# A change to a kernel

A Trainium2 kernel in Tile for eight cores. Each change is traced through the code before it is run; then its result is given, and at the end why.

## The inputs

From the reference program:

~~~python
kernel_name = 'mk_xattn_ffn_d1_seqx_r4_57e658'
~~~

The reference program's inputs, by name, type and shape, before any split over the cores:

~~~text
x: bfloat16 [4, 512, 256]
ctx_1024: bfloat16 [4, 1601, 256]
L0_xattn_Wq: bfloat16 [256, 256]
L0_xattn_bq: bfloat16 [256]
L0_xattn_Wk: bfloat16 [256, 256]
L0_xattn_bk: bfloat16 [256]
L0_xattn_Wv: bfloat16 [256, 256]
L0_xattn_bv: bfloat16 [256]
L0_xattn_Wo: bfloat16 [256, 256]
L0_xattn_bo: bfloat16 [256]
L0_ffn_gate_w: bfloat16 [8, 256]
L0_ffn_w_up: bfloat16 [8, 768, 256]
L0_ffn_w_down: bfloat16 [8, 256, 384]
L0_ffn_sg_gate: bfloat16 [384, 256]
L0_ffn_sg_up: bfloat16 [384, 256]
L0_ffn_sg_down: bfloat16 [256, 384]
~~~

## The kernel

This version passes the check below.

~~~python
from concourse import bass, mybir
from concourse.masks import make_identity
F32 = mybir.dt.float32
BF = mybir.dt.bfloat16
I32 = mybir.dt.int32
ACTF = mybir.ActivationFunctionType
ALU = mybir.AluOpType
def input_shard_spec():
    b = ("core_a", "core_b")
    return {"x": (b, None, None), "ctx_1024": (b, None, None)}
def kernel(tc, ins, outs):
    nc = tc.nc
    out = outs[0]
    x_d = ins["x"]
    ctx_d = ins["ctx_1024"]
    import contextlib
    with contextlib.ExitStack() as st:
        cst = st.enter_context(tc.sbuf_pool(name="cst", bufs=1))
        wk = st.enter_context(tc.sbuf_pool(name="wk", bufs=2))
        hp = st.enter_context(tc.sbuf_pool(name="hp", bufs=3))
        po = st.enter_context(tc.psum_pool(name="po", bufs=1))
        pa = contextlib.ExitStack()
        ps = pa.enter_context(tc.psum_pool(name="ps", bufs=3))
        ET = mybir.EngineType
        startup = contextlib.ExitStack()
        startup.enter_context(tc.manual_schedule(engines={ET.Pool, ET.PE, ET.DVE, ET.Activation}))
        warm = cst.tile([128, 512], BF, name="warm")
        nc.vector.memset(warm[:], 0.0)
        par_v = nc.vector.snap(nc.vector.partition_id() & 1)
        xa = cst.tile([128, 2, 2, 256], BF, name="xa")
        nc.sync.dma_start(out=xa[:], in_=x_d[0].rearrange("(t p two) d -> p t two d", t=2, p=128, two=2))
        ctxT = cst.tile([128, 2, 512], BF, name="ctxT")
        wnat = {}
        def load_w(n, eng):
            t = cst.tile([128, 2, 256], BF, name="nat" + n)
            eng.dma_start(out=t[:], in_=ins["L0_xattn_" + n].rearrange("(c p) d -> p c d", p=128))
            wnat[n] = t
        load_w("Wk", nc.sync)
        load_w("Wq", nc.sync)
        load_w("Wv", nc.sync)
        nc.sync.dma_start_transpose(out=ctxT[:], in_=ctx_d[0, 0:512, :])
        bqkv = cst.tile([128, 3, 2], BF, name="bqkv")
        bo_bc = cst.tile([128, 256], BF, name="bo_bc")
        gate_n = cst.tile([8, 256], BF, name="gate_n")
        WoT = cst.tile([128, 2, 256], BF, name="WoT")
        nc.sync.dma_start_transpose(out=WoT[:], in_=ins["L0_xattn_Wo"][:, :])
        nc.sync.dma_start(out=bo_bc[:], in_=ins["L0_xattn_bo"][None, :].to_broadcast([128, 256]))
        nc.sync.dma_start(out=gate_n[:], in_=ins["L0_ffn_gate_w"][:, :])
        def load_b(i, n):
            nc.gpsimd.dma_start(out=bqkv[:, i, :], in_=ins["L0_xattn_" + n].rearrange("(c p) -> p c", p=128))
        acw = cst.tile([128, 1], F32, name="acw")
        nc.vector.memset(acw[:], 0.0)
        nc.scalar.activation(out=acw[:], in_=acw[:], func=ACTF.Exp)
        hm = cst.tile([128, 8], F32, name="hm")
        nc.gpsimd.memset(hm[:], 1.0)
        nc.gpsimd.affine_select(out=hm[:], in_=hm[:], compare_op=ALU.is_ge, fill=0.0, base=0,
                                pattern=[[-16, 8]], channel_multiplier=1)
        nc.gpsimd.affine_select(out=hm[:], in_=hm[:], compare_op=ALU.is_ge, fill=0.0, base=15,
                                pattern=[[16, 8]], channel_multiplier=-1)
        hmB = cst.tile([128, 8, 128], BF, name="hmB")
        nc.vector.tensor_copy(out=hmB[:], in_=hm[:].unsqueeze(2).to_broadcast([128, 8, 128]))
        ident = cst.tile([128, 128], BF, name="ident")
        make_identity(nc, ident[:])
        mhalf = cst.tile([128, 2], F32, name="mhalf")
        nc.gpsimd.memset(mhalf[:], -0.5)
        load_b(0, "bk")
        load_b(1, "bq")
        M01 = cst.tile([128, 2, 64], BF, name="M01")
        nc.gpsimd.memset(M01[:], 1.0)
        nc.gpsimd.affine_select(out=M01[:], in_=M01[:], compare_op=ALU.is_ge, fill=0.0, base=0,
                                pattern=[[1, 2], [2, 64]], channel_multiplier=-1)
        PT = [cst.tile([128, 16, 256], BF, name="PT0"), cst.tile([128, 16, 512], BF, name="PT1")]
        V1 = cst.tile([128, 4, 16, 17], BF, name="V1")
        nc.vector.memset(V1[:, :, :, 16:17], 1.0)
        wg, wu, wd = [], [], []
        guT = cst.tile([128, 2, 384], BF, name="sgT")
        uuT = cst.tile([128, 2, 384], BF, name="suT")
        ddT = cst.tile([128, 3, 256], BF, name="sdT")
        nc.sync.dma_start_transpose(out=guT[:], in_=ins["L0_ffn_sg_gate"][:, :])
        nc.sync.dma_start_transpose(out=uuT[:], in_=ins["L0_ffn_sg_up"][:, :])
        nc.sync.dma_start_transpose(out=ddT[:], in_=ins["L0_ffn_sg_down"][:, :])
        wg.append(guT[:, :, :]); wu.append(uuT[:, :, :]); wd.append(ddT[:, :, :])
        upv = ins["L0_ffn_w_up"].rearrange("e r d -> (e r) d")
        dnv = ins["L0_ffn_w_down"].rearrange("e r d -> (e r) d")
        for e in range(0, 8, 2):
            upT = cst.tile([128, 2, 1536], BF, name=f"upT{e}")
            dnT = cst.tile([128, 3, 512], BF, name=f"dnT{e}")
            nc.sync.dma_start_transpose(out=upT[:], in_=upv[e * 768:(e + 2) * 768, :])
            nc.sync.dma_start_transpose(out=dnT[:], in_=dnv[e * 256:(e + 2) * 256, :])
            for k in range(2):
                wg.append(upT[:, :, k * 768:k * 768 + 384])
                wu.append(upT[:, :, k * 768 + 384:k * 768 + 768])
                wd.append(dnT[:, :, k * 256:(k + 1) * 256])
        def layernorm(src, dst, tag):
            mv = wk.tile([128, 2], F32, name="mv", tag="mv" + tag)
            st6 = wk.tile([128, 6], F32, name="st", tag="st" + tag)
            nc.vector.bn_stats(out=st6[:], in_=src)
            yield
            nc.vector.bn_aggr(out=mv[:], in_=st6[:])
            ve = wk.tile([128, 1], F32, name="ve", tag="ve" + tag)
            nc.vector.tensor_scalar(out=ve[:], in0=mv[:, 1:2], scalar1=1e-5, scalar2=None, op0=ALU.add)
            rstd = wk.tile([128, 1], F32, name="rstd", tag="rs" + tag)
            nc.gpsimd.tensor_tensor(out=rstd[:], in0=ve[:], in1=mhalf[:, 0:1], op=ALU.pow)
            yield
            nc.vector.tensor_scalar(out=dst, in0=src, scalar1=mv[:, 0:1], scalar2=rstd[:],
                                    op0=ALU.subtract, op1=ALU.mult)
            yield
        pw = ps.tile([128, 512], F32, name="pw", tag="s")
        def fill(n):
            for _ in range(n):
                nc.tensor.matmul(pw[:], warm[:, 0:128], warm[:], start=True, stop=True)
        WT = {"Wo": WoT}
        def wtrans(n, eng):
            p = ps.tile([128, 2, 256], BF, name="ptr", tag="s")
            for c in range(2):
                for o in range(2):
                    nc.tensor.transpose(p[:, c, o * 128:(o + 1) * 128], wnat[n][:, o, c * 128:(c + 1) * 128], ident[:])
            t = cst.tile([128, 2, 256], BF, name="T" + n)
            if eng is nc.scalar:
                nc.scalar.copy(out=t[:], in_=p[:])
            else:
                nc.vector.tensor_copy(out=t[:], in_=p[:])
            WT[n] = t
        KT = cst.tile([128, 2, 512], BF, name="KT")
        QTs = cst.tile([128, 2, 2, 128], BF, name="QTs")
        QTm = cst.tile([128, 2, 2, 8, 128], BF, name="QTm")
        b32 = cst.tile([128, 2, 2], F32, name="b32")
        def kproj(o):
            p = ps.tile([128, 512], F32, name="pk", tag="s")
            for c in range(2):
                nc.tensor.matmul(p[:], WT["Wk"][:, c, o * 128:(o + 1) * 128], ctxT[:, c, :], start=c == 0, stop=c == 1)
            nc.scalar.activation(out=KT[:, o, :], in_=p[:], func=ACTF.Identity, bias=b32[:, 0, o:o + 1])
        v_t = {}
        def vevac(kt2, eng):
            (eng.copy if eng is nc.scalar else eng.tensor_copy)(
                out=V1[:, 2 * kt2:2 * kt2 + 2, :, 0:16], in_=v_t[kt2][:].rearrange("p k (h d) -> p k h d", h=16))
        def vproj(kt2):
            p = (po if kt2 else ps).tile([128, 2, 256], F32, name="pv", tag="m" if kt2 else "s")
            for k in range(2):
                kt = kt2 * 2 + k
                for c in range(2):
                    nc.tensor.matmul(p[:, k, :], ctxT[:, c, kt * 128:(kt + 1) * 128], WT["Wv"][:, c, :], start=c == 0, stop=c == 1)
            v_t[kt2] = p
        xn = cst.tile([128, 2, 256], BF, name="xn")
        xnT = cst.tile([128, 2, 2, 128], BF, name="xnT")
        xsel = [xa[:, t, bass.ds(par_v, 1), :][:, 0, :] for t in range(2)]
        pq = [None, None]
        def xtrans(t):
            p = (po if t else ps).tile([128, 2, 128], BF, name="pxt", tag="m" if t else "s")
            for c in range(2):
                nc.tensor.transpose(p[:, c, :], xn[:, t, c * 128:(c + 1) * 128], ident[:])
            nc.vector.tensor_copy(out=xnT[:, t, :, :], in_=p[:])
        def qproj(t):
            pq[t] = (po if t else ps).tile([128, 2, 128], F32, name="pq", tag="m" if t else "s")
            for o in range(2):
                for c in range(2):
                    nc.tensor.matmul(pq[t][:, o, :], WT["Wq"][:, c, o * 128:(o + 1) * 128], xnT[:, t, c, :], start=c == 0, stop=c == 1)
        def qs(t, o):
            nc.vector.tensor_scalar(out=QTs[:, t, o, :], in0=pq[t][:, o, :], scalar1=b32[:, 1, o:o + 1], scalar2=0.25,
                                    op0=ALU.add, op1=ALU.mult)
        def qm(t, o, m0):
            nc.vector.tensor_tensor(out=QTm[:, t, o, m0:m0 + 4, :], in0=QTs[:, t, o, None, :].to_broadcast([128, 4, 128]),
                                    in1=hmB[:, m0:m0 + 4, :], op=ALU.mult)
        fill(4)
        pw = ps.tile([128, 512], F32, name="pw2", tag="s")
        fill(2)
        ln0 = layernorm(xsel[0], xn[:, 0, :], "a0")
        ln1 = layernorm(xsel[1], xn[:, 1, :], "a1")
        next(ln0)
        next(ln0)
        load_b(2, "bv")
        wtrans("Wk", nc.vector)
        wtrans("Wq", nc.scalar)
        next(ln0)
        next(ln1)
        wtrans("Wv", nc.scalar)
        xtrans(0)
        next(ln1)
        nc.vector.tensor_copy(out=b32[:], in_=bqkv[:, 0:2, :])
        kproj(0)
        qproj(0)
        qs(0, 0)
        qs(0, 1)
        qm(0, 0, 0)
        kproj(1)
        nc.gpsimd.memset(PT[0][:, :, 0:64], 0.0)
        par_p = nc.gpsimd.snap(nc.gpsimd.partition_id() & 1)
        bvT = cst.tile([128, 2, 128], BF, name="bvT")
        nc.gpsimd.tensor_copy(out=bvT[:], in_=bqkv[:, 2, :].unsqueeze(2).to_broadcast([128, 2, 128]))
        nc.gpsimd.memset(PT[1][:, :, 0:64], 0.0)
        xb = cst.tile([128, 2, 256], F32, name="xb")
        for t in range(2):
            nc.gpsimd.tensor_tensor(out=xb[:, t, :], in0=xa[:, t, bass.ds(par_p, 1), :][:, 0, :], in1=bo_bc[:], op=ALU.add)
        o_ps = [None, None]
        s_t = {}
        def korder(t):
            return [1, 0] if t == 0 else [3, 2, 0, 1]
        def heads(t, i):
            return slice(4 * i, 4 * i + 4) if t == 0 else slice(2 * i, 2 * i + 2)
        def scores(t, i):
            s = ps.tile([128, 2, 512], F32, name="s", tag="s")
            s_t[t, i] = s
            for n, kt in enumerate(korder(t)):
                lo = 64 if n == 0 else 0
                c0, c1 = max(0, 128 * n - 64), 128 * n + 64
                for g in range(2):
                    h = (4 * i + 2 * g) if t == 0 else 2 * i + g
                    c, m = h // 8, h % 8
                    lhs = KT[:, c, kt * 128:(kt + 1) * 128]
                    if t == 0:
                        nc.tensor.matmul(s[:, g, 0:384].rearrange("p (h q) -> p h q", h=2)[:, :, c0:c1], lhs,
                                         QTm[:, 0, c, m:m + 2, lo:128], start=True, stop=True)
                    else:
                        nc.tensor.matmul(s[:, g, c0:c1], lhs, QTm[:, 1, c, m, lo:128], start=True, stop=True)
        def soft(t, i):
            s = s_t.pop((t, i))
            P = PT[t][:, heads(t, i), :]
            if t == 0:
                nc.scalar.activation(out=P[:, :, 64:256].rearrange("p (g h) q -> p g h q", g=2),
                                     in_=s[:, :, 0:384].rearrange("p g (h q) -> p g h q", h=2), func=ACTF.Exp)
            else:
                nc.scalar.activation(out=P[:, :, 64:512], in_=s[:, :, 0:448], func=ACTF.Exp)
            D = P[:, :, 64:192].rearrange("p h (b q) -> p h b q", b=2)
            (nc.gpsimd if t else nc.vector).tensor_tensor(out=D, in0=D, in1=M[:, None, None, :].to_broadcast([128, 4 - 2 * t, 2, 64]),
                                                          op=ALU.mult)
        def pv(t, i):
            ko = korder(t)
            for h in range(16)[heads(t, i)]:
                for n, kt in enumerate(ko):
                    nc.tensor.matmul(o_ps[t][:, h, :], PT[t][:, h, 128 * n:128 * n + 128], V1[:, kt, h, :],
                                     start=n == 0, stop=n == len(ko) - 1)
        x1 = [cst.tile([128, 256], F32, name=f"x1_{t}") for t in range(2)]
        xT = [cst.tile([128, 2, 128], BF, name=f"xT{t}") for t in range(2)]
        xh = [cst.tile([128, 2, 128], BF, name=f"xh{t}") for t in range(2)]
        xs = [cst.tile([128, 2, 8, 128], BF, name=f"xs{t}") for t in range(2)]
        gT = cst.tile([128, 2, 8], BF, name="gT")
        def gate_trans():
            p = po.tile([128, 2, 8], BF, name="pg", tag="m")
            for c in range(2):
                nc.tensor.transpose(p[:, c, :], gate_n[:, c * 128:(c + 1) * 128], ident[0:8, 0:8])
            nc.vector.tensor_scalar(out=gT[:], in0=p[:], scalar1=-1.0, scalar2=None, op0=ALU.mult)
        safe = cst.tile([128, 2], BF, name="safe")
        def post(t, On=None):
            if On is None:
                o = o_ps[t]
                r = wk.tile([128, 16], F32, name="r", tag=f"r{t}")
                nc.vector.reciprocal(out=r[:], in_=o[:, :, 16])
                yield "r"
                On = wk.tile([128, 16, 16], BF, name="On", tag=f"On{t}")
                nc.vector.tensor_tensor(out=On[:], in0=o[:, :, 0:16], in1=r[:].unsqueeze(2).to_broadcast([128, 16, 16]), op=ALU.mult)
                ge = wk.tile([128, 16], F32, name="ge", tag=f"ge{t}")
                nc.vector.tensor_scalar(out=ge[:], in0=r[:], scalar1=1e-25, scalar2=None, op0=ALU.is_ge)
                nc.vector.scalar_tensor_tensor(out=ge[:], in0=r[:], scalar=1e25, in1=ge[:], op0=ALU.is_le, op1=ALU.mult,
                                               accum_out=safe[:, t:t + 1])
                yield "On"
            p = po.tile([128, 2, 128], BF, name="pOT", tag="m")
            Of = On[:].rearrange("p h d -> p (h d)")
            for c in range(2):
                nc.tensor.transpose(p[:, c, :], Of[:, c * 128:(c + 1) * 128], ident[:])
            OT = wk.tile([128, 2, 128], BF, name="OT", tag=f"OT{t}")
            nc.vector.tensor_copy(out=OT[:], in_=p[:])
            yield "OT"
            p = po.tile([128, 256], F32, name="pwo", tag="m")
            for c in range(2):
                nc.tensor.matmul(p[:], bvT[:, c, :], WT["Wo"][:, c, :], start=c == 0, stop=False)
            for c in range(2):
                nc.tensor.matmul(p[:], OT[:, c, :], WT["Wo"][:, c, :], start=False, stop=c == 1)
            nc.vector.tensor_tensor(out=x1[t][:], in0=p[:], in1=xb[:, t, :], op=ALU.add)
            yield "x1"
            x2 = wk.tile([128, 256], BF, name="x2", tag=f"x2_{t}")
            ln = layernorm(x1[t][:], x2[:], f"b{t}")
            next(ln)
            yield "bn"
            next(ln)
            yield "aggr"
            next(ln)
            yield "x2"
            p = po.tile([128, 2, 128], BF, name="px2", tag="m")
            for c in range(2):
                nc.tensor.transpose(p[:, c, :], x2[:, c * 128:(c + 1) * 128], ident[:])
            nc.vector.tensor_copy(out=xT[t][:], in_=p[:])
            yield "xT"
            nc.vector.tensor_scalar(out=xh[t][:], in0=xT[t][:], scalar1=0.5, scalar2=None, op0=ALU.mult)
            yield "xh"
            p = po.tile([128, 8], F32, name="plg", tag="m")
            for c in range(2):
                nc.tensor.matmul(p[:], xT[t][:, c, :], gT[:, c, :], start=c == 0, stop=c == 1)
            mx = wk.tile([128, 8], F32, name="mx", tag=f"mx{t}")
            nc.vector.max(out=mx[:], in_=p[:])
            ex = wk.tile([128, 8], F32, name="ex", tag=f"ex{t}")
            nc.scalar.activation(out=ex[:], in_=p[:], func=ACTF.Exp, bias=mx[:, 7:8], scale=-1.0)
            yield "max"
            em = wk.tile([128, 8], F32, name="em", tag=f"em{t}")
            sm = wk.tile([128, 1], F32, name="sm", tag=f"sm{t}")
            nc.vector.scalar_tensor_tensor(out=em[:], in0=p[:], scalar=mx[:, 6:7], in1=ex[:], op0=ALU.is_le, op1=ALU.mult,
                                           accum_out=sm[:])
            rs = wk.tile([128, 1], F32, name="rsm", tag=f"rsm{t}")
            nc.vector.reciprocal(out=rs[:], in_=sm[:])
            yield "em"
            comb = wk.tile([128, 8], F32, name="comb", tag=f"cb{t}")
            nc.vector.tensor_scalar(out=comb[:], in0=em[:], scalar1=rs[:], scalar2=0.5, op0=ALU.mult, op1=ALU.mult)
            yield "comb"
            D = wk.tile([128, 8, 128], BF, name="D", tag=f"D{t}")
            for q in range(2):
                for e in range(4 * q, 4 * q + 4):
                    nc.vector.tensor_scalar(out=D[:, e, :], in0=ident[:], scalar1=comb[:, e:e + 1], scalar2=None, op0=ALU.mult)
                yield "D"
                for c in range(2):
                    p = pf.tile([128, 512], F32, name="pxs", tag="gu")
                    nc.tensor.matmul(p[:], x2[:, c * 128:(c + 1) * 128],
                                     D[:, 4 * q:4 * q + 4, :].rearrange("p e q -> p (e q)"), start=True, stop=True)
                    ov = xs[t][:, c, 4 * q:4 * q + 4, :].rearrange("p e q -> p (e q)")
                    if c == 1 or t == 0:
                        nc.vector.tensor_copy(out=ov, in_=p[:])
                    else:
                        nc.scalar.copy(out=ov, in_=p[:])
                yield "xs"
        y_all = cst.tile([128, 2, 256], BF, name="y_all")
        every = cst.tile([128, 2, 8, 256], BF, name="every")
        y_ps = [None, None]
        h_t = {}
        g_t = {}
        def gu(t, e):
            ss = [pf.tile([128, 512], F32, name="ff", tag="gu") for b in range(2)]
            for b, (w, rhs) in enumerate(((wg[e], xT[t][:]), (wu[e], xh[t][:] if e == 0 else xs[t][:, :, e - 1, :]))):
                for h in range(3):
                    for c in range(2):
                        nc.tensor.matmul(ss[b][:, h * 128:(h + 1) * 128], w[:, c, h * 128:(h + 1) * 128], rhs[:, c, :],
                                         start=c == 0, stop=c == 1)
            th = hp.tile([128, 384], BF, name="th", tag="th")
            nc.scalar.activation(out=th[:], in_=ss[0][:, 0:384], func=ACTF.Tanh, scale=0.5)
            ub = hp.tile([128, 384], BF, name="ub", tag="ub")
            nc.scalar.copy(out=ub[:], in_=ss[1][:, 0:384])
            g_t[t, e] = ss[0], th, ub
        def glu1(t, e):
            g, th, ub = g_t.pop((t, e))
            a = hp.tile([128, 384], BF, name="a", tag="a")
            nc.vector.scalar_tensor_tensor(out=a[:], in0=th[:], scalar=1.0, in1=g[:, 0:384], op0=ALU.add, op1=ALU.mult)
            g_t[t, e] = a, ub
        def glu2(t, e):
            a, ub = g_t.pop((t, e))
            hh = hp.tile([128, 384], BF, name="hh", tag="hh")
            nc.vector.tensor_tensor(out=hh[:], in0=a[:], in1=ub[:], op=ALU.mult)
            h_t[t, e] = hh
        def down(t, e):
            if e == 0:
                y_ps[t] = po.tile([128, 256], F32, name="y", tag="oy")
            hh = h_t.pop((t, e))
            for h in range(3):
                nc.tensor.matmul(y_ps[t][:], hh[:, h * 128:(h + 1) * 128], wd[e][:, h, :],
                                 start=e == 0 and h == 0, stop=e == 8 and h == 2)
            if e == 8:
                nc.vector.tensor_tensor(out=y_all[:, t, :], in0=y_ps[t][:], in1=x1[t][:], op=ALU.add)
        ones = cst.tile([128, 2], BF, name="ones")
        nc.gpsimd.memset(ones[:], 1.0)
        def count_safe():
            p = po.tile([1, 2], F32, name="pcnt", tag="m")
            nc.tensor.matmul(p[:], ones[:, 0:1], safe[:], start=True, stop=True)
            n_safe = cst.tile([1, 1], I32, name="n_safe")
            with nc.allow_low_precision("counts"):
                nc.vector.reduce_sum(out=n_safe[:], in_=p[:], axis=mybir.AxisListType.X)
            return n_safe
        def exact_attention(t):
            nk = 256 * (t + 1)
            am = cst.tile([128, 2, 512], F32, name="am")
            nc.gpsimd.memset(am[:], 0.0)
            nc.gpsimd.affine_select(out=am[:], in_=am[:], compare_op=ALU.is_ge, fill=-3e38, base=256 * t,
                                    pattern=[[1, 2], [-1, 512]], channel_multiplier=2)
            On = wk.tile([128, 16, 16], BF, name="On", tag=f"On{t}")
            for h in range(16):
                c, m = h // 8, h % 8
                p = pf.tile([128, 512], F32, name="es", tag="gu")
                nc.tensor.matmul(p[:, 0:nk], QTm[:, t, c, m, :], KT[:, c, 0:nk], start=True, stop=True)
                sm = wk.tile([128, 512], F32, name="sm_", tag="esm")
                nc.vector.tensor_tensor(out=sm[:, 0:nk], in0=p[:, 0:nk], in1=am[:, bass.ds(par_v, 1), 0:nk][:, 0, :], op=ALU.add)
                mx = wk.tile([128, 2], F32, name="emx", tag="emx")
                nc.vector.reduce_max(out=mx[:, 0:1], in_=sm[:, 0:nk], axis=mybir.AxisListType.X)
                nc.vector.tensor_scalar(out=mx[:, 1:2], in0=mx[:, 0:1], scalar1=-1.0, scalar2=None, op0=ALU.mult)
                P = wk.tile([128, 512], BF, name="eP", tag="eP")
                rs = wk.tile([128, 2], F32, name="ers", tag="ers")
                nc.scalar.activation(out=P[:, 0:nk], in_=sm[:, 0:nk], func=ACTF.Exp, bias=mx[:, 1:2], accum_out=rs[:, 0:1])
                p = pf.tile([128, 512], BF, name="ept", tag="gu")
                for kt in range(nk // 128):
                    nc.tensor.transpose(p[:, kt * 128:(kt + 1) * 128], P[:, kt * 128:(kt + 1) * 128], ident[:])
                eT = wk.tile([128, 512], BF, name="eT", tag="eT")
                nc.vector.tensor_copy(out=eT[:, 0:nk], in_=p[:, 0:nk])
                p = pf.tile([128, 16], F32, name="eo", tag="gu")
                for kt in range(nk // 128):
                    nc.tensor.matmul(p[:], eT[:, kt * 128:(kt + 1) * 128], V1[:, kt, h, 0:16], start=kt == 0, stop=kt == nk // 128 - 1)
                nc.vector.reciprocal(out=rs[:, 1:2], in_=rs[:, 0:1])
                nc.vector.tensor_scalar(out=On[:, h, :], in0=p[:], scalar1=rs[:, 1:2], scalar2=None, op0=ALU.mult)
            return On
        def fallback(n_ok):
            with tc.If(n_ok < 4096, preferred_fallthrough_block=False):
                for t in range(2):
                    for _ in post(t, exact_attention(t)):
                        pass
                    for e in range(9):
                        gu(t, e)
                        glu1(t, e)
                        glu2(t, e)
                        down(t, e)
        def step(g):
            if g is not None:
                next(g, None)
        steps = [(0, i) for i in range(4)] + [(1, i) for i in range(8)]
        N = len(steps)
        posts = [None, None]
        def upto(g, *names):
            for name in names:
                while next(g) != name:
                    pass
        def upto(g, *names):
            for name in names:
                while next(g) != name:
                    pass
        scores(0, 0)
        next(ln1)
        qm(0, 0, 4)
        scores(0, 1)
        vproj(0)
        qm(0, 1, 0)
        xtrans(1)
        scores(0, 2)
        M = cst.tile([128, 64], BF, name="M")
        nc.vector.tensor_copy(out=M[:], in_=M01[:, bass.ds(par_v, 1), :])
        units = [(t, e) for t in range(2) for e in range(9)]
        o_ps[0] = po.tile([128, 16, 17], F32, name="o0", tag="oy")
        for n, (t, i) in enumerate(steps):
            early, late = {4: (None, "On"), 5: ("OT", "x1"), 6: ("bn", "aggr"), 7: ("x2", "xT"), 8: ("xh", "max"),
                           9: ("comb", "D"), 10: ("xs", "D"), 11: ("xs", None)}.get(n, (None, None))
            if n < N - 3:
                soft(t, i)
            if n == 0:
                qm(0, 1, 4)
                qproj(1)
                vevac(0, nc.scalar)
                scores(*steps[3])
                qs(1, 0)
                qs(1, 1)
                qm(1, 0, 0)
            elif n + 3 < N:
                if early:
                    upto(posts[0], early)
                scores(*steps[n + 3])
            elif early:
                upto(posts[0], early)
            if n == 1:
                qm(1, 0, 4)
                vproj(1)
            if n == 2:
                gate_trans()
            if n == 4:
                vevac(1, nc.scalar)
            if n in (3, 4):
                qm(1, 1, 4 * (n - 3))
            if n == N - 4:
                for k in range(N - 3, N):
                    soft(*steps[k])
                pa.close()
                pf = st.enter_context(tc.psum_pool(name="pf", bufs=6, reuse_waits="tile"))
            if n == N - 3:
                gu(*units[0])
            k = n - 1 if n < 5 else n - 2
            if k >= 0 and n != 5:
                if steps[k] == (1, 0):
                    o_ps[1] = po.tile([128, 16, 17], F32, name="o1", tag="oy")
                pv(*steps[k])
            if n == 4:
                posts[0] = post(0)
            if late:
                upto(posts[0], late)
        glu1(*units[0])
        pv(*steps[N - 2])
        gu(*units[1])
        pv(*steps[N - 1])
        posts[1] = post(1)
        upto(posts[1], "On")
        glu1(*units[1])
        glu2(*units[0])
        plan = (("OT", "x1"), ("bn", "aggr"), ("x2", None), ("xT", "xh"), ("max", None), ("em", "comb"), ("D", None), ("xs", "D"), ("xs", None))
        U = len(units)
        for n in range(U):
            A, B = plan[n] if n < len(plan) else (None, None)
            if n + 2 < U:
                gu(*units[n + 2])
                glu1(*units[n + 2])
            if A:
                upto(posts[1], A)
            down(*units[n])
            if n + 1 < U:
                glu2(*units[n + 1])
            if B:
                upto(posts[1], B)
            if n == 5:
                n_safe = count_safe()
            if n == U - 3:
                n_ok = nc.values_load(n_safe[0:1, 0:1], engines=[ET.PE, ET.DVE, ET.Activation, ET.Pool], min_val=0, max_val=4096)
        fallback(n_ok)
        st.enter_context(startup)
        with tc.collective(replica_groups=[list(range(8))], shared_outs=[every[:]], sems=1) as cc:
            (recv,) = cc.sems
            inc = cc.remote_dma_broadcast_einops(every[:], y_all[:], remote_sem=recv, repeat="R p t f -> S p t R f")
            cc.wait_inc(recv, inc, acquire=[every[:]])
        for t, eng in enumerate((nc.sync, nc.scalar)):
            eng.dma_start(out=out[:, 256 * t:256 * t + 256, :].rearrange("b (p two) d -> p b (two d)", two=2),
                          in_=every[:, t, :, :].rearrange("p (b two) d -> p b (two d)", two=2))
~~~

## The check

Each version is built for the chip and then run in the instruction-level simulator with its race detector on. The run must end, and the outputs must be finite and agree with the reference within bounds. A version can fail by a data race, a semaphore race, a deadlock, NaN or inf, wrong values, a read of memory that it has not written, or a refusal by the build. The simulator fills memory that was never written with NaN and refuses most reads of bytes that still belong to an earlier tile. Tile gives a tile its slot at its first write; tiles of one tag take their slots in the order in which the code first writes them, while other ready work may be reordered; a deadlock over slots is found when the kernel is built. The race detector takes semaphore waits and drains, with what follows from them, as order. Queue order serves between TensorE's matmuls and transposes, except in the row-tile case below; on another engine it does not order a compute instruction's write after an earlier compute instruction's read, whatever the distance. It also counts as data races, when nothing orders them, two engines on one PSUM bank and 32-partition quadrant, reads included; two matmuls from different row tiles of one tiling mode into one bank and quadrant; and two Pool instructions in which different Q7 cores both read or both write the same 16 partitions, the cores being counted from each operand's start partition. A wait on an engine's compute instruction covers its earlier compute instructions. Most reads of SBUF or PSUM bytes last written under another tensor's name are refused, padding included.

## Change 1, to the kernel above

~~~diff
--- before.py
+++ after.py
@@ -135,7 +135,7 @@
             (eng.copy if eng is nc.scalar else eng.tensor_copy)(
                 out=V1[:, 2 * kt2:2 * kt2 + 2, :, 0:16], in_=v_t[kt2][:].rearrange("p k (h d) -> p k h d", h=16))
         def vproj(kt2):
-            p = (po if kt2 else ps).tile([128, 2, 256], F32, name="pv", tag="m" if kt2 else "s")
+            p = po.tile([128, 2, 256], F32, name="pv", tag="m")
             for k in range(2):
                 kt = kt2 * 2 + k
                 for c in range(2):
@@ -146,20 +146,20 @@
         xsel = [xa[:, t, bass.ds(par_v, 1), :][:, 0, :] for t in range(2)]
         pq = [None, None]
         def xtrans(t):
-            p = (po if t else ps).tile([128, 2, 128], BF, name="pxt", tag="m" if t else "s")
+            p = (po if t else ps).tile([128, 2, 128], BF, name="pxt", tag="oy" if t else "s")
             for c in range(2):
                 nc.tensor.transpose(p[:, c, :], xn[:, t, c * 128:(c + 1) * 128], ident[:])
             nc.vector.tensor_copy(out=xnT[:, t, :, :], in_=p[:])
         def qproj(t):
-            pq[t] = (po if t else ps).tile([128, 2, 128], F32, name="pq", tag="m" if t else "s")
+            pq[t] = (po if t else ps).tile([128, 2, 128], F32, name="pq", tag="oy" if t else "s")
             for o in range(2):
                 for c in range(2):
                     nc.tensor.matmul(pq[t][:, o, :], WT["Wq"][:, c, o * 128:(o + 1) * 128], xnT[:, t, c, :], start=c == 0, stop=c == 1)
         def qs(t, o):
             nc.vector.tensor_scalar(out=QTs[:, t, o, :], in0=pq[t][:, o, :], scalar1=b32[:, 1, o:o + 1], scalar2=0.25,
                                     op0=ALU.add, op1=ALU.mult)
-        def qm(t, o, m0):
-            nc.vector.tensor_tensor(out=QTm[:, t, o, m0:m0 + 4, :], in0=QTs[:, t, o, None, :].to_broadcast([128, 4, 128]),
+        def qm(t, o, m0, eng=nc.vector):
+            eng.tensor_tensor(out=QTm[:, t, o, m0:m0 + 4, :], in0=QTs[:, t, o, None, :].to_broadcast([128, 4, 128]),
                                     in1=hmB[:, m0:m0 + 4, :], op=ALU.mult)
         fill(4)
         pw = ps.tile([128, 512], F32, name="pw2", tag="s")
@@ -180,8 +180,8 @@
         kproj(0)
         qproj(0)
         qs(0, 0)
+        qm(0, 0, 0)
         qs(0, 1)
-        qm(0, 0, 0)
         kproj(1)
         nc.gpsimd.memset(PT[0][:, :, 0:64], 0.0)
         par_p = nc.gpsimd.snap(nc.gpsimd.partition_id() & 1)
@@ -221,7 +221,7 @@
             else:
                 nc.scalar.activation(out=P[:, :, 64:512], in_=s[:, :, 0:448], func=ACTF.Exp)
             D = P[:, :, 64:192].rearrange("p h (b q) -> p h b q", b=2)
-            (nc.gpsimd if t else nc.vector).tensor_tensor(out=D, in0=D, in1=M[:, None, None, :].to_broadcast([128, 4 - 2 * t, 2, 64]),
+            nc.vector.tensor_tensor(out=D, in0=D, in1=M[:, None, None, :].to_broadcast([128, 4 - 2 * t, 2, 64]),
                                                           op=ALU.mult)
         def pv(t, i):
             ko = korder(t)
@@ -231,14 +231,14 @@
                                      start=n == 0, stop=n == len(ko) - 1)
         x1 = [cst.tile([128, 256], F32, name=f"x1_{t}") for t in range(2)]
         xT = [cst.tile([128, 2, 128], BF, name=f"xT{t}") for t in range(2)]
-        xh = [cst.tile([128, 2, 128], BF, name=f"xh{t}") for t in range(2)]
-        xs = [cst.tile([128, 2, 8, 128], BF, name=f"xs{t}") for t in range(2)]
+        yacc = [cst.tile([128, 256], F32, name=f"yacc{t}") for t in range(2)]
+        comb = [cst.tile([128, 8], F32, name=f"comb{t}") for t in range(2)]
         gT = cst.tile([128, 2, 8], BF, name="gT")
         def gate_trans():
             p = po.tile([128, 2, 8], BF, name="pg", tag="m")
             for c in range(2):
                 nc.tensor.transpose(p[:, c, :], gate_n[:, c * 128:(c + 1) * 128], ident[0:8, 0:8])
-            nc.vector.tensor_scalar(out=gT[:], in0=p[:], scalar1=-1.0, scalar2=None, op0=ALU.mult)
+            nc.vector.tensor_copy(out=gT[:], in_=p[:])
         safe = cst.tile([128, 2], BF, name="safe")
         def post(t, On=None):
             if On is None:
@@ -280,77 +280,61 @@
                 nc.tensor.transpose(p[:, c, :], x2[:, c * 128:(c + 1) * 128], ident[:])
             nc.vector.tensor_copy(out=xT[t][:], in_=p[:])
             yield "xT"
-            nc.vector.tensor_scalar(out=xh[t][:], in0=xT[t][:], scalar1=0.5, scalar2=None, op0=ALU.mult)
-            yield "xh"
             p = po.tile([128, 8], F32, name="plg", tag="m")
             for c in range(2):
                 nc.tensor.matmul(p[:], xT[t][:, c, :], gT[:, c, :], start=c == 0, stop=c == 1)
+            yield "lg"
             mx = wk.tile([128, 8], F32, name="mx", tag=f"mx{t}")
             nc.vector.max(out=mx[:], in_=p[:])
-            ex = wk.tile([128, 8], F32, name="ex", tag=f"ex{t}")
-            nc.scalar.activation(out=ex[:], in_=p[:], func=ACTF.Exp, bias=mx[:, 7:8], scale=-1.0)
+            hb = wk.tile([128, 1], F32, name="hb", tag=f"hb{t}")
+            nc.vector.tensor_scalar(out=hb[:], in0=mx[:, 0:1], scalar1=mx[:, 1:2], scalar2=-0.5, op0=ALU.add, op1=ALU.mult)
+            top = wk.tile([128, 8], F32, name="top", tag=f"top{t}")
+            nc.vector.tensor_scalar(out=top[:], in0=p[:], scalar1=mx[:, 1:2], scalar2=0.5, op0=ALU.is_ge, op1=ALU.mult)
             yield "max"
-            em = wk.tile([128, 8], F32, name="em", tag=f"em{t}")
-            sm = wk.tile([128, 1], F32, name="sm", tag=f"sm{t}")
-            nc.vector.scalar_tensor_tensor(out=em[:], in0=p[:], scalar=mx[:, 6:7], in1=ex[:], op0=ALU.is_le, op1=ALU.mult,
-                                           accum_out=sm[:])
-            rs = wk.tile([128, 1], F32, name="rsm", tag=f"rsm{t}")
-            nc.vector.reciprocal(out=rs[:], in_=sm[:])
-            yield "em"
-            comb = wk.tile([128, 8], F32, name="comb", tag=f"cb{t}")
-            nc.vector.tensor_scalar(out=comb[:], in0=em[:], scalar1=rs[:], scalar2=0.5, op0=ALU.mult, op1=ALU.mult)
+            th = wk.tile([128, 8], F32, name="gth", tag=f"gth{t}")
+            nc.scalar.activation(out=th[:], in_=p[:], func=ACTF.Tanh, bias=hb[:])
+            nc.vector.scalar_tensor_tensor(out=comb[t][:], in0=th[:], scalar=1.0, in1=top[:], op0=ALU.add, op1=ALU.mult)
             yield "comb"
-            D = wk.tile([128, 8, 128], BF, name="D", tag=f"D{t}")
-            for q in range(2):
-                for e in range(4 * q, 4 * q + 4):
-                    nc.vector.tensor_scalar(out=D[:, e, :], in0=ident[:], scalar1=comb[:, e:e + 1], scalar2=None, op0=ALU.mult)
-                yield "D"
-                for c in range(2):
-                    p = pf.tile([128, 512], F32, name="pxs", tag="gu")
-                    nc.tensor.matmul(p[:], x2[:, c * 128:(c + 1) * 128],
-                                     D[:, 4 * q:4 * q + 4, :].rearrange("p e q -> p (e q)"), start=True, stop=True)
-                    ov = xs[t][:, c, 4 * q:4 * q + 4, :].rearrange("p e q -> p (e q)")
-                    if c == 1 or t == 0:
-                        nc.vector.tensor_copy(out=ov, in_=p[:])
-                    else:
-                        nc.scalar.copy(out=ov, in_=p[:])
-                yield "xs"
         y_all = cst.tile([128, 2, 256], BF, name="y_all")
         every = cst.tile([128, 2, 8, 256], BF, name="every")
-        y_ps = [None, None]
+        y_ps = {}
         h_t = {}
         g_t = {}
         def gu(t, e):
-            ss = [pf.tile([128, 512], F32, name="ff", tag="gu") for b in range(2)]
-            for b, (w, rhs) in enumerate(((wg[e], xT[t][:]), (wu[e], xh[t][:] if e == 0 else xs[t][:, :, e - 1, :]))):
+            ss = [pf.tile([128, 512], F32, name="ff", tag="gu", bufs=5) for b in range(2)]
+            for b, w in enumerate((wg[e], wu[e])):
                 for h in range(3):
                     for c in range(2):
-                        nc.tensor.matmul(ss[b][:, h * 128:(h + 1) * 128], w[:, c, h * 128:(h + 1) * 128], rhs[:, c, :],
+                        nc.tensor.matmul(ss[b][:, h * 128:(h + 1) * 128], w[:, c, h * 128:(h + 1) * 128], xT[t][:, c, :],
                                          start=c == 0, stop=c == 1)
+            g_t[t, e] = ss
+        def silu(t, e):
+            g, u = g_t[t, e]
+            sg = hp.tile([128, 384], BF, name="sg", tag="sg")
+            nc.scalar.activation(out=sg[:], in_=g[:, 0:384], func=ACTF.Silu)
+            g_t[t, e] = sg, u
+        def silu2(t, e):
+            g, u = g_t[t, e]
             th = hp.tile([128, 384], BF, name="th", tag="th")
-            nc.scalar.activation(out=th[:], in_=ss[0][:, 0:384], func=ACTF.Tanh, scale=0.5)
-            ub = hp.tile([128, 384], BF, name="ub", tag="ub")
-            nc.scalar.copy(out=ub[:], in_=ss[1][:, 0:384])
-            g_t[t, e] = ss[0], th, ub
-        def glu1(t, e):
-            g, th, ub = g_t.pop((t, e))
-            a = hp.tile([128, 384], BF, name="a", tag="a")
-            nc.vector.scalar_tensor_tensor(out=a[:], in0=th[:], scalar=1.0, in1=g[:, 0:384], op0=ALU.add, op1=ALU.mult)
-            g_t[t, e] = a, ub
-        def glu2(t, e):
-            a, ub = g_t.pop((t, e))
+            nc.scalar.activation(out=th[:], in_=g[:, 0:384], func=ACTF.Tanh, scale=0.5)
+            sg = hp.tile([128, 384], BF, name="sg", tag="sg")
+            nc.vector.scalar_tensor_tensor(out=sg[:], in0=th[:], scalar=1.0, in1=g[:, 0:384], op0=ALU.add, op1=ALU.mult)
+            g_t[t, e] = sg, u
+        def glu(t, e):
+            sg, u = g_t.pop((t, e))
             hh = hp.tile([128, 384], BF, name="hh", tag="hh")
-            nc.vector.tensor_tensor(out=hh[:], in0=a[:], in1=ub[:], op=ALU.mult)
+            nc.vector.tensor_tensor(out=hh[:], in0=u[:, 0:384], in1=sg[:], op=ALU.mult)
             h_t[t, e] = hh
         def down(t, e):
-            if e == 0:
-                y_ps[t] = po.tile([128, 256], F32, name="y", tag="oy")
+            y = pf.tile([128, 256], F32, name="y", tag="y") if e % 2 == 0 or (t, e) == (0, 1) else po.tile([128, 256], F32, name="y", tag="oy")
             hh = h_t.pop((t, e))
             for h in range(3):
-                nc.tensor.matmul(y_ps[t][:], hh[:, h * 128:(h + 1) * 128], wd[e][:, h, :],
-                                 start=e == 0 and h == 0, stop=e == 8 and h == 2)
-            if e == 8:
-                nc.vector.tensor_tensor(out=y_all[:, t, :], in0=y_ps[t][:], in1=x1[t][:], op=ALU.add)
+                nc.tensor.matmul(y[:], hh[:, h * 128:(h + 1) * 128], wd[e][:, h, :], start=h == 0, stop=h == 2)
+            y_ps[t, e] = y
+        def accum(t, e, s0=1.0):
+            sc = s0 if e == 0 else comb[t][:, e - 1:e]
+            nc.vector.scalar_tensor_tensor(out=yacc[t][:] if e < 8 else y_all[:, t, :], in0=y_ps.pop((t, e))[:], scalar=sc,
+                                           in1=x1[t][:] if e == 0 else yacc[t][:], op0=ALU.mult, op1=ALU.add)
         ones = cst.tile([128, 2], BF, name="ones")
         nc.gpsimd.memset(ones[:], 1.0)
         def count_safe():
@@ -369,7 +353,7 @@
             On = wk.tile([128, 16, 16], BF, name="On", tag=f"On{t}")
             for h in range(16):
                 c, m = h // 8, h % 8
-                p = pf.tile([128, 512], F32, name="es", tag="gu")
+                p = pf.tile([128, 512], F32, name="es", tag="gu", bufs=5)
                 nc.tensor.matmul(p[:, 0:nk], QTm[:, t, c, m, :], KT[:, c, 0:nk], start=True, stop=True)
                 sm = wk.tile([128, 512], F32, name="sm_", tag="esm")
                 nc.vector.tensor_tensor(out=sm[:, 0:nk], in0=p[:, 0:nk], in1=am[:, bass.ds(par_v, 1), 0:nk][:, 0, :], op=ALU.add)
@@ -379,12 +363,12 @@
                 P = wk.tile([128, 512], BF, name="eP", tag="eP")
                 rs = wk.tile([128, 2], F32, name="ers", tag="ers")
                 nc.scalar.activation(out=P[:, 0:nk], in_=sm[:, 0:nk], func=ACTF.Exp, bias=mx[:, 1:2], accum_out=rs[:, 0:1])
-                p = pf.tile([128, 512], BF, name="ept", tag="gu")
+                p = pf.tile([128, 512], BF, name="ept", tag="gu", bufs=5)
                 for kt in range(nk // 128):
                     nc.tensor.transpose(p[:, kt * 128:(kt + 1) * 128], P[:, kt * 128:(kt + 1) * 128], ident[:])
                 eT = wk.tile([128, 512], BF, name="eT", tag="eT")
                 nc.vector.tensor_copy(out=eT[:, 0:nk], in_=p[:, 0:nk])
-                p = pf.tile([128, 16], F32, name="eo", tag="gu")
+                p = pf.tile([128, 16], F32, name="eo", tag="gu", bufs=5)
                 for kt in range(nk // 128):
                     nc.tensor.matmul(p[:], eT[:, kt * 128:(kt + 1) * 128], V1[:, kt, h, 0:16], start=kt == 0, stop=kt == nk // 128 - 1)
                 nc.vector.reciprocal(out=rs[:, 1:2], in_=rs[:, 0:1])
@@ -397,102 +381,83 @@
                         pass
                     for e in range(9):
                         gu(t, e)
-                        glu1(t, e)
-                        glu2(t, e)
+                        silu(t, e)
+                        glu(t, e)
                         down(t, e)
-        def step(g):
-            if g is not None:
-                next(g, None)
-        steps = [(0, i) for i in range(4)] + [(1, i) for i in range(8)]
-        N = len(steps)
-        posts = [None, None]
+                        accum(t, e)
         def upto(g, *names):
             for name in names:
                 while next(g) != name:
                     pass
-        def upto(g, *names):
-            for name in names:
-                while next(g) != name:
-                    pass
+        steps = [(0, i) for i in range(4)] + [(1, i) for i in range(8)]
+        N = len(steps)
+        units = [(t, e) for t in range(2) for e in range(9)]
+        U = len(units)
+        M = cst.tile([128, 64], BF, name="M")
         scores(0, 0)
         next(ln1)
         qm(0, 0, 4)
+        xtrans(1)
         scores(0, 1)
+        qm(0, 1, 0)
+        qproj(1)
+        nc.vector.tensor_copy(out=M[:], in_=M01[:, bass.ds(par_v, 1), :])
+        scores(0, 2)
         vproj(0)
-        qm(0, 1, 0)
-        xtrans(1)
-        scores(0, 2)
-        M = cst.tile([128, 64], BF, name="M")
-        nc.vector.tensor_copy(out=M[:], in_=M01[:, bass.ds(par_v, 1), :])
-        units = [(t, e) for t in range(2) for e in range(9)]
-        o_ps[0] = po.tile([128, 16, 17], F32, name="o0", tag="oy")
+        posts = [None, None]
         for n, (t, i) in enumerate(steps):
-            early, late = {4: (None, "On"), 5: ("OT", "x1"), 6: ("bn", "aggr"), 7: ("x2", "xT"), 8: ("xh", "max"),
-                           9: ("comb", "D"), 10: ("xs", "D"), 11: ("xs", None)}.get(n, (None, None))
-            if n < N - 3:
-                soft(t, i)
+            soft(t, i)
             if n == 0:
                 qm(0, 1, 4)
-                qproj(1)
-                vevac(0, nc.scalar)
-                scores(*steps[3])
                 qs(1, 0)
                 qs(1, 1)
-                qm(1, 0, 0)
-            elif n + 3 < N:
-                if early:
-                    upto(posts[0], early)
+                for m0 in (0, 4):
+                    qm(1, 1, m0, nc.gpsimd)
+            if n + 3 < N:
                 scores(*steps[n + 3])
-            elif early:
-                upto(posts[0], early)
+            if n in (1, 2):
+                qm(1, 0, 4 * (n - 1))
             if n == 1:
-                qm(1, 0, 4)
+                vevac(0, nc.scalar)
                 vproj(1)
-            if n == 2:
+                o_ps[0] = po.tile([128, 16, 17], F32, name="o0", tag="oy")
+            if n == 3:
+                vevac(1, nc.scalar)
                 gate_trans()
-            if n == 4:
-                vevac(1, nc.scalar)
-            if n in (3, 4):
-                qm(1, 1, 4 * (n - 3))
-            if n == N - 4:
-                for k in range(N - 3, N):
-                    soft(*steps[k])
-                pa.close()
-                pf = st.enter_context(tc.psum_pool(name="pf", bufs=6, reuse_waits="tile"))
-            if n == N - 3:
+            if n == 10:
                 gu(*units[0])
-            k = n - 1 if n < 5 else n - 2
-            if k >= 0 and n != 5:
-                if steps[k] == (1, 0):
+                silu2(*units[0])
+                glu(*units[0])
+            if n >= 1:
+                if steps[n - 1] == (1, 0):
                     o_ps[1] = po.tile([128, 16, 17], F32, name="o1", tag="oy")
-                pv(*steps[k])
+                pv(*steps[n - 1])
             if n == 4:
                 posts[0] = post(0)
-            if late:
-                upto(posts[0], late)
-        glu1(*units[0])
-        pv(*steps[N - 2])
+            piece = {4: "On", 5: "OT", 6: "bn", 7: "aggr", 8: "x2", 9: "xT", 10: "lg", 11: "comb"}.get(n)
+            if piece:
+                upto(posts[0], piece)
+            if n == 8:
+                pa.close()
+                pf = st.enter_context(tc.psum_pool(name="pf", bufs=1, reuse_waits="tile"))
         gu(*units[1])
+        silu(*units[1])
         pv(*steps[N - 1])
+        glu(*units[1])
         posts[1] = post(1)
         upto(posts[1], "On")
-        glu1(*units[1])
-        glu2(*units[0])
-        plan = (("OT", "x1"), ("bn", "aggr"), ("x2", None), ("xT", "xh"), ("max", None), ("em", "comb"), ("D", None), ("xs", "D"), ("xs", None))
-        U = len(units)
+        plan = ("OT", "x1", "bn", "aggr", "x2", "xT", "lg", "comb")
         for n in range(U):
-            A, B = plan[n] if n < len(plan) else (None, None)
             if n + 2 < U:
                 gu(*units[n + 2])
-                glu1(*units[n + 2])
-            if A:
-                upto(posts[1], A)
+                silu(*units[n + 2])
             down(*units[n])
-            if n + 1 < U:
-                glu2(*units[n + 1])
-            if B:
-                upto(posts[1], B)
-            if n == 5:
+            if n + 2 < U:
+                glu(*units[n + 2])
+            accum(*units[n], 0.5 if n == 0 else 1.0)
+            if n < len(plan):
+                upto(posts[1], plan[n])
+            if n == len(plan):
                 n_safe = count_safe()
             if n == U - 3:
                 n_ok = nc.values_load(n_safe[0:1, 0:1], engines=[ET.PE, ET.DVE, ET.Activation, ET.Pool], min_val=0, max_val=4096)
~~~

### Trace

1. The diff in order, without judgement.
 - `vproj`: both halves move to `po` tag "m"; tag "s" loses one tile.
 - `xtrans(1)` and `qproj(1)`: tag "m" becomes "oy".
 - `qm`: gains an `eng` argument. `qm(0,0,0)` moves before `qs(0,1)`.
 - `soft`: the mask multiply is always on VectorE.
 - `xh` and `xs` go; `yacc` and `comb` tiles come. `gT` is no longer negated.
 - `post`: the gate becomes a tanh form with `hb`, `top`, `gth`; the D/xs stage goes.
 - `gu`: tag "gu" with bufs=5. `silu`, `silu2`, `glu` and `accum` are new. `down` writes one PSUM tile per expert in `pf` "y" or `po` "oy".
 - `exact_attention` and `fallback` follow these names.
 - The main schedule is rewritten: prologue order, `qm(1,·,·)` placement, close of `ps` at n=8, `pf` with 5+1 banks, and the tail plan.

2. PSUM space. `po` holds "m" and "oy", one bank each (`o0` is 16·17·4 = 1088 bytes). `ps` has 3 slots of 2·512·4 = 4096 bytes, 6 banks. Later `pf` has 5 banks "gu" plus 1 "y", again 6. The total stays 8, so space closes. SBUF shrinks: `xs` alone gave back 8192 bytes per partition, and `yacc` adds 2048.

3. Tag "m", one slot. `vproj(0)` is written in the prologue and read by `vevac(0, nc.scalar)` at n=1; `vproj(1)` follows in the code at n=1 and is read by `vevac(1, nc.scalar)` at n=3; then `gate_trans()`, then the tiles of `post`. `plg` lives from "lg" to "comb" (n=10, 11 for t=0; n=6, 7 for t=1), and `pcnt` comes at n=8. No first write precedes, in code order, the last read of the tile before it. Closed.

4. Tag "oy". `pxt` is copied within `xtrans(1)`; `pq` is read by `qs(1,0)` and `qs(1,1)` at n=0; `o0` is first written by `pv(steps[0])` at n=1. `o0` is finished by `pv(steps[3])` at n=4, and `upto(posts[0], "On")` reads it in the same trip. `o1` starts at n=5 and is read by "On" after `pv(steps[11])`. The first y in "oy" is (0,3). Closed.

5. Does `QTm` hold its values before each scores read? For t=0: `scores(0,0)` reads c=0, m 0..3, written by `qm(0,0,0)`. `scores(0,1)` reads m 4..7, after `qm(0,0,4)`. `scores(0,2)` reads c=1, m 0..3, after `qm(0,1,0)`. `scores(0,3)`, issued at n=0, follows `qm(0,1,4)`. All four close.

6. For t=1 the head is `2 * i + g`. Step 4 is (1,0): h = 0, 1, so c=0, m=0, 1. Its operand is `QTm[:, 1, c, m, lo:128]`. It is issued by `scores(*steps[n + 3])` at n=1. Which line writes `QTm[:, 1, 0, 0:4, :]` before that?
 At n=0 the printed calls are `qm(0, 1, 4)`, `qs(1, 0)`, `qs(1, 1)` and `qm(1, 1, m0, nc.gpsimd)` for m0 = 0 and 4. These last two fill `QTm[:, 1, 1, ...]`, the c=1 half.
 The c=0 half is written by `if n in (1, 2): qm(1, 0, 4 * (n - 1))`. At n=1 that is `qm(1,0,0)`, and it stands after `scores(*steps[n + 3])` in the same trip.
 The old schedule called `qm(1, 0, 0)` at n=0; that call is deleted. The suspicion stands: the matmuls of (1,0) come first in the program.

7. Could something else order them rightly or fill the bytes? `QTm` comes from `cst` with bufs=1 and has no memset; `qm` is its only writer. Dependencies are taken in the order in which the code records accesses, so the later write becomes a write after a read and waits for the matmuls. TensorE and VectorE are under the manual schedule in any case. The read therefore precedes the write on every schedule.

8. Later trips. n=2: step 5 reads m 2, 3, written at n=1. n=3: step 6 reads m 4, 5, written at n=2. n=5: step 8 reads c=1, m 0, 1, written on GpSimd at n=0. Only step (1,0) is hit, with heads 0 and 1 of the second query tile, four key tiles each.

9. What the matmuls take in: the `QTm[:, 1, 0, 0:2, :]` bytes, 64 or 128 columns each, hold the simulator's fill for unwritten memory. If execution carried on, NaN would enter `s`, pass through Exp into `PT[1]` and spoil `o1`. The origin is a read of bytes that nothing has written.

10. The gate. With `hb` = -(l1+l2)/2, tanh(l1+hb) is tanh((l1-l2)/2), and (1+tanh)·0.5 is the two-way softmax weight. `top` selects the two largest with `is_ge` against `mx[:, 1:2]`. `silu2` yields twice silu, and `accum(*units[0], 0.5)` repays it; the fallback uses `silu` with 1.0. Values agree.

11. Operands. `glu` and `silu2` have one PSUM tensor input each, and so has `accum`; the Trainium skill's PSUM page allows at most one for VectorE. The GpSimd `qm` has only SBUF operands, as that page requires of GpSimd. Closed.

12. `pa.close()` at n=8 precedes `soft` of steps 9, 10, 11. If `pf` lays "gu" from the same base, `gu(*units[0])` at n=10 covers only step 9's banks, already read by `soft` at n=9, and `gu(*units[1])` covers step 10's. No cycle follows with ACT's in-order `silu2` before `soft` of step 11. The layout itself is not printed, so this stays conditional.

13. Tail: `gu` of unit 9 is issued at n=7, after `xT[1]` at n=5; `comb[1]` at n=7 precedes `accum` of (1,1) at n=10. Slots of "gu" are freed by `glu` before reuse. Closed.

14. Ranking. The certain fault is step 6: at n=1 TensorE reads `QTm[:, 1, 0, 0:2, :]` before its first write, on every schedule. Step 12 is only conditional and comes later. The forecast is a failure by a read of never-written memory; the nearest alternative is the same fault reported as NaN.

Verdict before the run: it reads memory that it has not written, or goes out of bounds (chance of passing: 4 in 100).

### Result

The version deadlocked.

~~~text
concourse.bass_interp.DeadlockException: Deadlock detected!
Core 0, ins I-517, BassTilePoolBoundary (release boundary of pool ps) from kernel.py::441 deadlocked waiting for instruction I-568, InstActivation from kernel.py::222 to complete in instruction I-517
Core 0, ins I-517, BassTilePoolBoundary (release boundary of pool ps) from kernel.py::441 deadlocked waiting for instruction I-2371, BassTileRelease from test.py::544 to start in instruction I-517
Core 0, ins I-518, BassTilePoolBoundary (alloc boundary of pool pf) from kernel.py::442 deadlocked waiting for instruction I-517, BassTilePoolBoundary (release boundary of pool ps) from kernel.py::441 to start in instruction I-518
Core 0, ins I-539, InstMatmult from kernel.py::308 deadlocked waiting for instruction I-518, BassTilePoolBoundary (alloc boundary of pool pf) from kernel.py::442 to complete in instruction I-539
Core 0, ins I-540, InstMatmult from kernel.py::308 deadlocked waiting for instruction I-518, BassTilePoolBoundary (alloc boundary of pool pf) from kernel.py::442 to complete in instruction I-540
Core 0, ins I-540, InstMatmult from kernel.py::308 deadlocked waiting for instruction I-539, InstMatmult from kernel.py::308 to start in instruction I-540
Core 0, ins I-541, InstMatmult from kernel.py::308 deadlocked waiting for instruction I-540, InstMatmult from kernel.py::308 to start in instruction I-541
Core 0, ins I-542, InstMatmult from kernel.py::308 deadlocked waiting for instruction I-518, BassTilePoolBoundary (alloc
~~~

## Trying a fix

The release boundary I-517 of `ps` waits for I-568, a `soft` Exp of t=1; `pf`'s boundary I-518 waits for I-517, and matmuls I-539 to I-541, likely of `gu(*units[0])`, wait for I-518. The message is cut there. The change closes `ps` at n=8 and writes `gu` and `silu2` at n=10, but `soft` of step 11 at n=11. ScalarE keeps code order: that Exp stands behind `silu2`'s Tanh, which needs `gu`, which needs the boundary. Trace step 12 weighed slots, not the whole-pool boundary. The close and unit 0 must follow the last `soft`; n=11 supplies this and leaves every `soft` in place. Trace step 6's separate fault is mended too: `qm(1, 0, 0)` must precede `scores(1, 0)` at n=1.

~~~diff
--- before.py
+++ after.py
@@ -414,8 +414,8 @@
                 for m0 in (0, 4):
                     qm(1, 1, m0, nc.gpsimd)
+            if n in (1, 2):
+                qm(1, 0, 4 * (n - 1))
             if n + 3 < N:
                 scores(*steps[n + 3])
-            if n in (1, 2):
-                qm(1, 0, 4 * (n - 1))
             if n == 1:
                 vevac(0, nc.scalar)
@@ -425,5 +425,7 @@
                 vevac(1, nc.scalar)
                 gate_trans()
-            if n == 10:
+            if n == 11:
+                pa.close()
+                pf = st.enter_context(tc.psum_pool(name="pf", bufs=1, reuse_waits="tile"))
                 gu(*units[0])
                 silu2(*units[0])
@@ -438,7 +440,4 @@
             if piece:
                 upto(posts[0], piece)
-            if n == 8:
-                pa.close()
-                pf = st.enter_context(tc.psum_pool(name="pf", bufs=1, reuse_waits="tile"))
         gu(*units[1])
         silu(*units[1])
~~~

At n=11 every read of a `ps` tile is written before the close, so the boundary needs nothing behind `silu2`. PSUM stays at 2 + 6 banks, and no `post` piece uses `pf`. `xT[0]` exists since n=9, and unit 0 is still finished before its `down`. The moved `qm` needs only `QTs` from n=0. The remaining risk is a fault in the rewritten tail or fallback that the deadlock hid; recounting slots there shows none. Chance of passing: 82 in 100.

The patched version passed the check.

The pass confirms that closing `ps` after the last `soft` removes the cycle. It does not prove the `qm` hunk, which no run tested alone; the patched version was not run on a chip. The patch cures the fault for the check. It gives up unit 0's start at n=10. Issuing the last three `soft` calls before a close at n=8 would keep that. "needs only `QTs`" is false: `qm` also reads `hmB`.

## Why change 1 failed

In the build, closing a PSUM pool makes a later pool on its bytes wait for the release of the whole old pool, so no access to an old tile may stand on an in-order engine behind work that needs the new pool. The message's two boundaries show that wait, and `manual_schedule` with `ET.Activation` fixes ScalarE's order. Before the change, `for k in range(N - 3, N):` issued the last three `soft` calls ahead of `pa.close()`.

The second fault, which the deadlock hid, has its own rule: a read recorded before the first write of its bytes cannot be ordered after it, since the write then waits for the read. The old `qm(1, 0, 0)` at n=0 stood before `scores` of (1, 0).

On a chip. The build stops while the instructions are being ordered, so no program exists and nothing reaches a chip.

On a chip. The build stops while the instructions are being ordered, so no program exists and nothing reaches a chip.

The trace in hindsight. Step 12 went wrong. It found the early `pa.close()` and the order of `silu2` before the last `soft`, then wrote "No cycle follows". It weighed only the banks that each `gu` covers, perhaps because of `reuse_waits="tile"`, so the unprinted bank layout seemed to decide the case. The diff deleted the loop that issued the last three `soft` calls before the close; asking why it stood there would have shown the hazard.

Steps 6 and 7 hold from the printed order. That fault was not reached, because the build stopped first; the patched version moves the `qm` lines ahead. Step 14 ranked wrongly: a deadlock found in the build precedes any simulated read. Step 1 has a slip without effect: only `vproj(0)` moves to tag "m", since `vproj(1)` was there before.

To carry over. When a change moves the close of a PSUM pool, list every access to its tiles issued after the close. Check whether an in-order engine queues such an access behind work that needs the successor pool; count the whole pool, not single banks.
